# A change to a kernel

A Trainium2 kernel in raw Bass. Each change is traced through the code before it is run; then its result is given, and at the end why.

## The inputs

From the reference program:

~~~python
kernel_name = 'mk_seq_postln_d1_jaxref_r4_ed1e14'
~~~

The reference program's inputs, by name, type and shape:

~~~text
L0_attn_x: float32 [8, 512, 256]
L0_attn_Wqkv: float32 [256, 768]
L0_attn_Wout: float32 [256, 256]
L0_ffn_w1_w: float32 [1024, 256]
L0_ffn_w1_s: float32 [1024]
L0_ffn_w2_w: float32 [1024, 256]
L0_ffn_w2_s: float32 [1024]
L0_ffn_h1_w: float32 [1024, 1024]
L0_ffn_h1_s: float32 [1024]
L0_ffn_h2_w: float32 [1024, 1024]
L0_ffn_h2_s: float32 [1024]
L0_ffn_w3_w: float32 [256, 1024]
L0_ffn_w3_s: float32 [256]
~~~

## The kernel

This version passes the check below. Parts that the changes do not touch are left out, as marked.

~~~python
from contextlib import ExitStack
import numpy as np
import concourse.bass as bass
from concourse import mybir
ALU = mybir.AluOpType
ACT = mybir.ActivationFunctionType
AX = mybir.AxisListType
F32 = mybir.dt.float32
F32R = mybir.dt.float32r
U8 = mybir.dt.uint8
P = 128
NB = 8
TB = 512
NT = TB // P
D = 256
KD = D // P
H = 16
HD = D // H
HALF = HD // 2
HID = 1024
KH = HID // P
WINDOW = 128
EPS = 1e-5
GH = 4
NG = H // GH
STEPS = NG * NT
SLOT = 64
PARTS = 3 * HD
NST = 4
MASKED = 3e38
GLU_COLS = 2 * KD * P
HID_COLS = KH * P
W3_COLS = D
PACK = GLU_COLS + 2 * HID_COLS + W3_COLS
NPIECE = 4
PIECE = PACK // NPIECE
QKV_STEP = {2: 0, 5: 1, 9: 2, 12: 3}
STACK_STEP = {s: s - 5 for s in range(5, STEPS)}
LATE_STACK = {s: STEPS - 5 + s for s in range(5)}
SHARED_STEPS = (3, 4, 5, 7, 8, 9, 11, 12, 13, 15)
LAST_SHARED_STEPS = (3, 4, 5, 8, 9, 12, 13)
def shared_uses(b, s, first, flush):
    if first:
        return {7: 0, 11: 1, 15: 2}[s]
    before_block = len(SHARED_STEPS) * b - 7
    if flush:
        return before_block + LAST_SHARED_STEPS.index(s)
    return before_block + SHARED_STEPS.index(s)
def wait_count(eng, sem, count):
    if not isinstance(count, int) or count > 0:
        eng.wait_ge(sem, count)
def over_blocks(eng, block):
    block(0, 0, True, False)
    with eng.Fori(0, (NB - 2) // 2) as pair:
        for j in (1, 2):
            block(pair * 2 + j, j % 2, False, False)
    block(NB - 1, (NB - 1) % 2, False, True)
def build(nc, x, xT, wqkv, wout, wffn, s1, s2, sh1, sh2, s3, cos, sin, lower, upper, bias, ident, out):
    x_v = x.rearrange("(b t p) d -> b p t d", b=NB, t=NT)
    out_v = out.rearrange("(b t p) d -> b p t d", b=NB, t=NT)
    with ExitStack() as ctx:
        def scratch(name, shape, dt=F32):
            return nc.dram_tensor(name, shape, dt, kind="Internal").ap()
# ... lines 64 to 69 left out
        cursor = [base]
        def sb(name, shape, dt=F32):
            size = int(np.prod(shape[1:])) * (1 if dt == U8 else 4)
            at = cursor[0]
            cursor[0] += (size + 31) // 32 * 32
            return nc.alloc_sbuf_tensor_at(name, shape, dt, offset=at)
        def bank(name):
            return ctx.enter_context(nc.psum_tensor(name, [P, 512], F32))
        def sem(name):
            return ctx.enter_context(nc.semaphore(name))
# ... lines 80 to 99 left out
        merged_s = [sb(f"merged_s{i}", [P, GH, P]) for i in range(2)]
        low = [sb(f"low{i}", [P, GH]) for i in range(2)]
        prob = [sb(f"prob{i}", [P, GH, P]) for i in range(2)]
        probT = [sb(f"probT{i}", [P, GH, 2 * P]) for i in range(2)]
        headT = sb("headT", [P, TB])
        denom = sb("denom", [P, NT, GH])
        att = sb("att", [P, NT, D])
        attT_hi, attT_lo = sb("attT_hi", [P, KD, TB], F32R), sb("attT_lo", [P, KD, TB], F32R)
        res = sb("res", [P, NT, D])
        x1T_s = sb("x1T_s", [P, KD, TB])
        cos_s, sin_s, nsin_s = (sb(n, [P, NT, 2, HALF]) for n in ("cos_s", "sin_s", "nsin_s"))
        lower_s, upper_s, bias_s = (sb(n, [P, P]) for n in ("lower_s", "upper_s", "bias_s"))
        take_s = sb("take_s", [P, P], U8)
        piece = sb("piece", [P, PIECE])
        piece_hi, piece_lo = sb("piece_hi", [P, PIECE], F32R), sb("piece_lo", [P, PIECE], F32R)
        a_end = cursor[0]
        wq_f = nc.alloc_sbuf_tensor_at("wq_f", [P, KD, 3 * D], F32, offset=a_end)
        wo_f = nc.alloc_sbuf_tensor_at("wo_f", [P, KD, D], F32, offset=a_end + 4 * KD * 3 * D)
        a_end += 4 * KD * 4 * D
        cursor[0] = phase_base
        wh2_hi = sb("wh2_hi", [P, KH, HID_COLS], F32R)
        bc_base = cursor[0]
# ... lines 122 to 133 left out
        cursor[0] = bc_base
        wh2_lo = sb("wh2_lo", [P, KH, HID_COLS], F32R)
        assert cursor[0] <= after_glu
        cursor[0] = after_glu
# ... lines 138 to 140 left out
        cursor[0] = after_h1w
        w3_hi, w3_lo = sb("w3_hi", [P, KH, D], F32R), sb("w3_lo", [P, KH, D], F32R)
        assert cursor[0] <= after_bx
        cursor[0] = after_bx
# ... lines 145 to 157 left out
        ps_probT, ps_head, ps_shared = banks[5], banks[6], banks[7]
        SETUP_BANKS = (ps_stack, ps_head)
# ... lines 160 to 162 left out
        N_CONST = 12
        const_in = sem("const_in")
# ... lines 165 to 172 left out
        stack_hi, stack_hi2, stack_lo = sem("stack_hi"), sem("stack_hi2"), sem("stack_lo")
        stackT_done, stackT_read = sem("stackT_done"), sem("stackT_read")
        score_done, copied, merged, low_ready = sem("score_done"), sem("copied"), sem("merged"), sem("low_ready")
        exp_done, probT_done, probT_read = sem("exp_done"), sem("probT_done"), sem("probT_read")
        head_done, head_read = sem("head_done"), sem("head_read")
        shared_done, shared_read, shared_hi = sem("shared_done"), sem("shared_read"), sem("shared_hi")
        denom_ready = sem("denom_ready")
        stats_ready, mean_ready, rstd_step, rstd_ready = (
            sem("stats_ready"), sem("mean_ready"), sem("rstd_step"), sem("rstd_ready"))
        x1_ready, x1_out, x1T_out = sem("x1_ready"), sem("x1_out"), sem("x1T_out")
# ... lines 183 to 202 left out
        def _(sp):
# ... lines 204 to 207 left out
            for dst, src in ((ident_s, ident), (cos_s, cos), (sin_s, sin[0]), (nsin_s, sin[1]), (lower_s, lower),
                             (upper_s, upper), (bias_s, bias), (s1_s, s1), (s2_s, s2),
                             (sh1_s, sh1), (sh2_s, sh2), (s3_s, s3)):
                sp.dma_start(dst[:], src).then_inc(const_in, 16)
            def results(b, flush):
                sp.wait_ge(x1_ready, 2 * b + 2)
                sp.dma_start(x1_d[b], res[:]).then_inc(x1_out, 16)
                sp.wait_ge(shared_read, shared_uses(b + 1, 13, False, flush) + 1)
                sp.dma_start(x1T_d[b], x1T_s[:]).then_inc(x1T_out, 16)
            def store_piece(b, q):
                sp.wait_ge(piece_lo_ready, NPIECE * b + q + 1)
                sp.dma_start(w_hi_d[b, :, q * PIECE:(q + 1) * PIECE], piece_hi[:].bitcast(F32)).then_inc(piece_out, 16)
                sp.dma_start(w_lo_d[b, :, q * PIECE:(q + 1) * PIECE], piece_lo[:].bitcast(F32)).then_inc(piece_out, 16)
            def phase_a(b, par, first, last):
                if not last:
                    sp.wait_ge(xT_ready, b + 1)
                    sp.dma_start(xT_s[:], xT[b + 1]).then_inc(xT_in, 16)
                wait_count(sp, x_in, 16 * b)
                sp.dma_start(x_s[par][:], x_v[b]).then_inc(x_in, 16)
                for q in range(NPIECE):
                    if q:
                        store_piece(b, q - 1)
                    elif not first:
                        store_piece(b - 1, NPIECE - 1)
                    sp.dma_start(piece[:], wffn[b, :, q * PIECE:(q + 1) * PIECE]).then_inc(piece_in, 16)
                if not first:
                    results(b - 1, False)
# ... lines 235 to 272 left out
            def load_h1(b, k):
                wait_count(sp, h1_split, KH * b + k - 3)
                sp.dma_start(h1_in[k % 4][:], h1_d[b, :, k, :]).then_inc(h1_in_s[k % 4], 16)
            def results_c(b):
                sp.wait_ge(y_ready, 2 * (b + 1))
                sp.dma_start(out_v[b], y_s[:]).then_inc(y_out, 16)
# ... lines 279 to 293 left out
        def _(pe):
            def qkv(b, t, kc):
                if t == 0:
                    pe.wait_ge(xT_ready, b + 1)
                if kc == 0:
                    wait_count(pe, qk_read, NT * b + t)
                    wait_count(pe, v_read, NT * b + t)
                if True:
                    xh = xT_hi[:, kc, t * P:(t + 1) * P]
                    xl = xT_lo[:, kc, t * P:(t + 1) * P]
                    for n, (a, w) in enumerate(((xh, wq_hi), (xh, wq_lo), (xl, wq_hi))):
                        first, last = kc == 0 and n == 0, kc == KD - 1 and n == 2
                        pe.matmul(ps_qk[:, :], a, w[:, kc, 0:2 * D], start=first, stop=last)
                        mm = pe.matmul(ps_v[:, 0:D], a, w[:, kc, 2 * D:3 * D], start=first, stop=last)
                if kc == KD - 1:
                    mm.then_inc(qkv_done, 1)
            def stack_transpose(b, g, in_turn=(ps_stack,)):
                t, part = g // NST, g % NST
                wait_count(pe, stackT_read, STEPS * b + g + 1 - len(in_turn))
                dst = in_turn[g % len(in_turn)][:, :].bitcast(F32R)
                pe.wait_ge(stack_lo, 2 * (NT * b + t + 1))
                pe.wait_ge(stack_hi2, 2 * (NT * b + t + 1))
                flat = stack[t % 2][:].rearrange("p h s d -> p (h s d)")
                at = (part % 2) * H * SLOT + (part // 2) * 4 * P
                for j in range(4):
                    mm = pe.transpose(dst[:, j * P:(j + 1) * P], flat[:, at + j * P:at + (j + 1) * P],
                                      ident_r[:, :])
                mm.then_inc(stackT_done, 1)
# ... lines 322 to 337 left out
                        if j == 1:
                            mm.then_inc(score_done, 1)
            def prob_transpose(b, s):
                wait_count(pe, probT_read, STEPS * b + s)
                pe.wait_ge(exp_done, STEPS * b + s + 1)
                for c in range(GH):
                    mm = pe.transpose(ps_probT[:, c * P:(c + 1) * P], prob[s % 2][:, c, :], ident_s[:, :])
                mm.then_inc(probT_done, 1)
            def weigh(b, par, s, j):
                hg = s // NT
                if j == 0:
                    wait_count(pe, head_read, NG * b + hg)
                n = 2 * P if j < NT - 1 else P
                for c in range(GH):
                    mm = pe.matmul(ps_head[32 * c:32 * c + 32, j * P:j * P + n], v_s[par][:, j, hg * GH + c, :],
                                   probT[j % 2][:, c, 0:n], start=(j == 0), stop=(j == NT - 1),
                                   skip_group_check=True)
                mm.then_inc(head_done, 1)
            def weigh_behind(b, par, s):
                i = s % NT
                if i >= 1:
                    pe.wait_ge(probT_read, STEPS * b + s + 1)
                    weigh(b, par, s, i - 1)
                if i == NT - 1:
                    weigh(b, par, s, i)
            def to_tokens(b, hg, no):
                pe.wait_ge(head_read, NG * b + hg + 1)
                wait_count(pe, shared_read, no)
                for t in range(NT):
                    mm = pe.transpose(ps_shared[:, t * P:(t + 1) * P], headT[:, t * P:(t + 1) * P], ident_s[:, :])
                mm.then_inc(shared_done, 1)
            def turn(src, kc, no):
                pe.wait_ge(shared_read, no)
                for t in range(NT):
                    mm = pe.transpose(ps_shared[:, t * P:(t + 1) * P], src[:, t, kc * P:(kc + 1) * P], ident_s[:, :])
                mm.then_inc(shared_done, 1)
            def project(pair, no):
                pe.wait_ge(shared_read, no)
                n = 0
                for u in range(2):
                    t = 2 * pair + u
                    for kc in range(KD):
                        ah, al = (a[:, kc, t * P:(t + 1) * P] for a in (attT_hi, attT_lo))
                        for a, w in ((ah, wo_hi), (ah, wo_lo), (al, wo_hi)):
                            mm = pe.matmul(ps_shared[:, u * D:(u + 1) * D], a, w[:, kc, :], start=(n == 0),
                                           stop=(n % 6 == 5), skip_group_check=True)
                            n += 1
                mm.then_inc(shared_done, 1)
            def shared(b, s, first, flush):
                if s not in SHARED_STEPS or (first and s not in (7, 11, 15)) or (flush and s not in LAST_SHARED_STEPS):
                    return
                no = shared_uses(b, s, first, flush)
                if s % 4 == 3:
                    if s == 3:
                        to_tokens(b - 1, NG - 1, no)
                    else:
                        to_tokens(b, s // 4 - 1, no)
                elif s in (4, 5):
                    turn(att, s - 4, no)
                elif s in (8, 9):
                    project(s - 8, no)
                else:
                    pe.wait_ge(x1_ready, 2 * b)
                    turn(res, s - 12, no)
            def phase_a(b, par, first, last):
                for s in range(STEPS):
                    scores(b, par, s)
                    if s in STACK_STEP and not last:
                        stack_transpose(b + 1, STACK_STEP[s])
                    if s in LATE_STACK:
                        stack_transpose(b, LATE_STACK[s])
                    for kc in range(KD):
                        if s + 1 - kc in QKV_STEP and not last:
                            qkv(b + 1, QKV_STEP[s + 1 - kc], kc)
                    if s >= 3:
                        weigh_behind(b, par, s - 3)
                    elif not first:
                        weigh_behind(b - 1, 1 - par, s - 3 + STEPS)
                    if s >= 2:
                        prob_transpose(b, s - 2)
                    elif not first:
                        prob_transpose(b - 1, s - 2 + STEPS)
                    shared(b, s, first, False)
# ... lines 421 to 428 left out
                    stack_transpose(0, g, SETUP_BANKS)
            pe.wait_ge(wattn_split, 3)
            over_blocks(pe, phase_a)
            for s in range(14):
                if s < 3:
                    weigh_behind(NB - 1, 1, s - 3 + STEPS)
                if s < 2:
                    prob_transpose(NB - 1, s - 2 + STEPS)
                shared(NB, s, False, True)
            pe.wait_ge(shared_read, shared_uses(NB, 13, False, True) + 1)
            def split_products(acc, w_hi, w_lo, a_hi, a_lo, start, stop):
                pe.matmul(acc, w_hi, a_hi, start=start, stop=False)
                pe.matmul(acc, w_hi, a_lo, start=False, stop=False)
                return pe.matmul(acc, w_lo, a_hi, start=False, stop=stop)
# ... lines 443 to 513 left out
        def _(act):
            def split_x(b):
                act.wait_ge(xT_in, 16 * (b + 1))
                wait_count(act, qkv_done, NT * b)
                act.activation(xT_hi[:], xT_s[:], ACT.Copy).then_inc(xT_hi_ready, 1)
            def stage_v(b, par, t):
                act.wait_ge(qkv_done, NT * b + t + 1)
                wait_count(act, head_done, STEPS * (b - 1))
                act.activation(v_s[par][:, t, :, 0:HD], ps_v[:, 0:D].rearrange("p (h d) -> p h d", d=HD),
                               ACT.Copy).then_inc(v_read, 1)
            def stage_hi(b, t):
                act.wait_ge(rope_sum, NT * b + t + 1)
                wait_count(act, stackT_done, NST * (NT * b + t - 1))
                st = stack[t % 2]
                src = qk_s[t % 2][:].rearrange("p (h d) -> p h d", d=HD)
                act.activation(st[:, :, 0, :], src, ACT.Copy).then_inc(stack_hi, 1)
                act.activation(st[:, 0:H, 1, :], src[:, 0:H, :], ACT.Copy).then_inc(stack_hi2, 1)
                act.activation(st[:, H:2 * H, 2, :], src[:, H:2 * H, :], ACT.Copy).then_inc(stack_hi2, 1)
            def stack_out(b, par, g, in_turn=(ps_stack,)):
                t, part = g // NST, g % NST
                dst = (qT, kT)[part % 2][par]
                act.wait_ge(stackT_done, NST * NT * b + g + 1)
                if g == 0:
                    wait_count(act, score_done, 2 * STEPS * (b - 1))
                act.activation(dst[:, 4 * (part // 2):4 * (part // 2) + 4, t * P:(t + 1) * P],
                               in_turn[g % len(in_turn)][:, :].rearrange("p (j n) -> p j n", n=P), ACT.Copy).then_inc(stackT_read, 1)
            def copy_scores(b, s):
                for r in range(2):
                    act.wait_ge(score_done, 2 * (STEPS * b + s) + r + 1)
                    wait_count(act, exp_done, STEPS * b + s - 1)
                    act.activation(merged_s[s % 2][:, r::2, :],
                                   ps_score[r][:, :].rearrange("p (h n) -> p h n", h=2)[:, :, P:2 * P],
                                   ACT.Copy).then_inc(copied, 1)
            def exponentials(b, s):
                act.wait_ge(low_ready, STEPS * b + s + 1)
                wait_count(act, probT_done, STEPS * b + s - 1)
                for c in range(GH):
                    a = act.activation(prob[s % 2][:, c, :], merged_s[s % 2][:, c, :], ACT.Exp,
                                       bias=low[s % 2][:, c:c + 1], scale=-1.0)
                a.then_inc(exp_done, 1)
            def head_out(b, hg, turned):
                act.wait_ge(head_done, STEPS * b + NT * hg + NT)
                wait_count(act, shared_done, turned)
                act.activation(headT[:, :], ps_head[:, :], ACT.Copy).then_inc(head_read, 1)
            def shared(b, s, first, flush):
                if first or s not in (4, 5, 12, 13):
                    return
                act.wait_ge(shared_done, shared_uses(b, s, first, flush) + 1)
                if s in (4, 5):
                    act.activation(attT_hi[:, s - 4, :], ps_shared[:, :], ACT.Copy).then_inc(shared_hi, 1)
                else:
                    if s == 12:
                        act.wait_ge(x1T_out, 16 * b)
                    act.activation(x1T_s[:, s - 12, :], ps_shared[:, :], ACT.Copy).then_inc(shared_read, 1)
            def phase_a(b, par, first, last):
                for s in range(STEPS):
                    if s % NT:
                        copy_scores(b, s)
                    if s:
                        exponentials(b, s - 1)
                    elif not first:
                        exponentials(b - 1, STEPS - 1)
                    if s == 0 and not last:
                        split_x(b + 1)
                    if s in STACK_STEP and not last:
                        stack_out(b + 1, 1 - par, STACK_STEP[s])
                    if s in LATE_STACK:
                        stack_out(b, par, LATE_STACK[s])
                    if s - 1 in QKV_STEP and not last:
                        stage_v(b + 1, 1 - par, QKV_STEP[s - 1])
                        stage_hi(b + 1, QKV_STEP[s - 1])
                    if s % NT == 2:
                        if s >= 6:
                            head_out(b, s // NT - 1, 0 if first and s == 6 else shared_uses(b, s - 3, first, False) + 1)
                        elif not first:
                            head_out(b - 1, NG - 1, shared_uses(b - 1, 15, False, False) + 1)
                    shared(b, s, first, False)
            act.wait_ge(wattn_in[0], 16)
            act.activation(wq_hi[:, 0], wq_f[:, 0], ACT.Copy).then_inc(wattn_hi, 1)
            split_x(0)
            act.wait_ge(wattn_in[1], 16)
# ... lines 595 to 600 left out
                    stack_out(0, 0, g, SETUP_BANKS)
                stage_hi(0, t)
            over_blocks(act, phase_a)
            exponentials(NB - 1, STEPS - 1)
            for s in range(14):
                if s == 2:
                    head_out(NB - 1, NG - 1, shared_uses(NB - 1, 15, False, False) + 1)
                shared(NB, s, False, True)
            def split_bx(b):
                act.wait_ge(bx_in, 16 * (b + 1))
                wait_count(act, up_done, KH * b)
                act.activation(bx_hi[:], bx_s[:], ACT.Copy).then_inc(bx_hi_ready, 1)
# ... lines 613 to 664 left out
        def _(dve):
# ... lines 666 to 674 left out
            def rope(b, t):
                dve.wait_ge(qkv_done, NT * b + t + 1)
                wait_count(dve, rope_sum, NT * b + t)
                x4 = ps_qk[:, :].rearrange("p (q h d) -> p q h d", q=2, d=HD)
                b4 = rope_b[:].rearrange("p (q h d) -> p q h d", q=2, d=HD)
                a3 = rope_a[:].rearrange("p (q g e) -> p q g e", q=2, e=HALF)
                x3 = ps_qk[:, :].rearrange("p (q g e) -> p q g e", q=2, e=HALF)
                dve.tensor_tensor(a3, x3, cos_s[:, t].unsqueeze(2).broadcast_to([P, 2, 2 * H, HALF]),
                                  ALU.mult).then_inc(rope_terms, 1)
                dve.tensor_tensor(b4[:, :, :, 0:HALF], x4[:, :, :, HALF:HD],
                                  nsin_s[:, t].unsqueeze(2).broadcast_to([P, 2, H, HALF]),
                                  ALU.mult).then_inc(rope_terms, 1)
                dve.tensor_tensor(b4[:, :, :, HALF:HD], x4[:, :, :, 0:HALF],
                                  sin_s[:, t].unsqueeze(2).broadcast_to([P, 2, H, HALF]),
                                  ALU.mult).then_inc(qk_read, 1)
            def merge(b, s):
                for r in range(2):
                    dst = merged_s[s % 2][:, r::2, :]
                    src = ps_score[r][:, :].rearrange("p (h n) -> p h n", h=2)[:, :, 0:P]
                    if s % NT == 0:
                        dve.wait_ge(score_done, 2 * (STEPS * b + s) + r + 1)
                        wait_count(dve, exp_done, STEPS * b + s - 1)
                        dve.tensor_tensor(dst, src, bias_s[:].unsqueeze(1).broadcast_to([P, 2, P]),
                                          ALU.add).then_inc(merged, 1)
                    else:
                        dve.wait_ge(copied, 2 * (NT - 1) * (NG * b + s // NT) + 2 * (s % NT - 1) + r + 1)
                        dve.nop(nofuse=True)
                        dve.copy_predicated(dst, take_s[:].unsqueeze(1).broadcast_to([P, 2, P]),
                                            src).then_inc(merged, 1)
                dve.wait_ge(merged, 2 * (STEPS * b + s) + 2)
                wait_count(dve, exp_done, STEPS * b + s - 1)
                dve.tensor_reduce(low[s % 2][:], merged_s[s % 2][:], AX.X, ALU.min).then_inc(low_ready, 1)
            def probs_out(b, s):
                i = s % NT
                src = ps_probT[:, :].rearrange("p (c n) -> p c n", n=P)
                dve.wait_ge(probT_done, STEPS * b + s + 1)
                wait_count(dve, head_done, STEPS * b + s - 1)
                op = dve.tensor_tensor(probT[i % 2][:, :, 0:P], src,
                                       lower_s[:].unsqueeze(1).broadcast_to([P, GH, P]), ALU.mult)
                if i:
                    op = dve.tensor_tensor(probT[(i - 1) % 2][:, :, P:2 * P], src,
                                           upper_s[:].unsqueeze(1).broadcast_to([P, GH, P]), ALU.mult)
                op.then_inc(probT_read, 1)
            def normalise(b, hg, no):
                dve.wait_ge(shared_done, no + 1)
                sums = ps_shared[:, :].rearrange("p (t c e) -> p t c e", c=GH, e=2 * HD)
                dve.reciprocal(denom[:], sums[:, :, :, HD]).then_inc(denom_ready, 1)
                dve.wait_ge(denom_ready, NG * b + hg + 1)
                dst = att[:].rearrange("p t (g c d) -> p t g c d", g=NG, d=HD)[:, :, hg]
                dve.tensor_tensor(dst, sums[:, :, :, 0:HD], denom[:].unsqueeze(3).broadcast_to([P, NT, GH, HD]),
                                  ALU.mult).then_inc(shared_read, 1)
            def residual(b, par, pair, no):
                dve.wait_ge(shared_done, no + 1)
                if pair == 0:
                    dve.wait_ge(x_in, 16 * (b + 1))
                    dve.wait_ge(x1_out, 16 * (b + 1))
                r = res[:, 2 * pair:2 * pair + 2, :]
                dve.tensor_tensor(r, ps_shared[:, :].rearrange("p (t d) -> p t d", t=2),
                                  x_s[par][:, 2 * pair:2 * pair + 2, :], ALU.add).then_inc(shared_read, 1)
                dve.wait_ge(shared_read, no + 1)
                statistics(res, pair, b, stats_ready, mean_ready)
# ... lines 736 to 742 left out
            def normed(src, dst, pair, b, rstd_sem, ready):
                dve.wait_ge(rstd_sem, 2 * b + pair + 1)
                for u in range(2):
                    t = 2 * pair + u
                    op = dve.tensor_scalar(dst[:, t, :], src[:, t, :], meanvar[:, t, 0:1], rstd[:, t:t + 1],
                                           ALU.subtract, ALU.mult)
                op.then_inc(ready, 1)
            def shared(b, par, s, first, flush):
                if s not in SHARED_STEPS or (first and s not in (7, 11, 15)) or (flush and s not in LAST_SHARED_STEPS):
                    return
                no = shared_uses(b, s, first, flush)
                if s == 3:
                    normalise(b - 1, NG - 1, no)
                elif s % 4 == 3:
                    normalise(b, s // 4 - 1, no)
                elif s in (4, 5):
                    dve.wait_ge(shared_hi, KD * (b - 1) + s - 3)
                    dve.tensor_tensor(attT_lo[:, s - 4, :], ps_shared[:, :], attT_hi[:, s - 4, :].bitcast(F32),
                                      ALU.subtract).then_inc(shared_read, 1)
                elif s in (8, 9):
                    residual(b - 1, 1 - par, s - 8, no)
            def phase_a(b, par, first, last):
                for s in range(STEPS):
                    merge(b, s)
                    if s >= 2:
                        probs_out(b, s - 2)
                    elif not first:
                        probs_out(b - 1, s - 2 + STEPS)
                    if s in (10, 11) and not first:
                        normed(res, res, s - 10, b - 1, rstd_ready, x1_ready)
                    if s in QKV_STEP and not last:
                        rope(b + 1, QKV_STEP[s])
                    shared(b, par, s, first, False)
            for kc in range(KD):
                dve.wait_ge(wattn_hi, kc + 1)
                dve.tensor_tensor(wq_lo[:, kc], wq_f[:, kc], wq_hi[:, kc].bitcast(F32),
                                  ALU.subtract).then_inc(wattn_split, 1)
            dve.wait_ge(wattn_hi, 3)
            dve.tensor_tensor(wo_lo[:], wo_f[:], wo_hi[:].bitcast(F32), ALU.subtract).then_inc(wattn_split, 1)
            for t in range(NT):
                rope(0, t)
            over_blocks(dve, phase_a)
            for s in range(14):
                if s < 2:
                    probs_out(NB - 1, s - 2 + STEPS)
                if s in (10, 11):
                    normed(res, res, s - 10, NB - 1, rstd_ready, x1_ready)
                shared(NB, 0, s, False, True)
            def split_bx(b):
                dve.wait_ge(bx_hi_ready, b + 1)
                dve.tensor_tensor(bx_lo[:], bx_s[:], bx_hi[:].bitcast(F32), ALU.subtract).then_inc(bx_ready, 1)
# ... lines 794 to 846 left out
        def _(pool):
            def split_x(b):
                pool.wait_ge(xT_hi_ready, b + 1)
                pool.tensor_tensor(xT_lo[:], xT_s[:], xT_hi[:].bitcast(F32), ALU.subtract).then_inc(xT_ready, 1)
            def rotate(b, t):
                pool.wait_ge(rope_terms, 2 * (NT * b + t + 1))
                pool.wait_ge(qk_read, NT * b + t + 1)
                wait_count(pool, stack_hi2, 2 * (NT * b + t - 1))
                wait_count(pool, stack_lo, 2 * (NT * b + t - 1))
                pool.tensor_tensor(qk_s[t % 2][:], rope_a[:], rope_b[:], ALU.add).then_inc(rope_sum, 1)
            def stack_low(b, t):
                st = stack[t % 2]
                src = qk_s[t % 2][:].rearrange("p (h d) -> p h d", d=HD)
                pool.wait_ge(stack_hi, NT * b + t + 1)
                pool.tensor_tensor(st[:, 0:H, 2, :], src[:, 0:H, :], st[:, 0:H, 0, :].bitcast(F32),
                                   ALU.subtract).then_inc(stack_lo, 1)
                pool.tensor_tensor(st[:, H:2 * H, 1, :], src[:, H:2 * H, :], st[:, H:2 * H, 0, :].bitcast(F32),
                                   ALU.subtract).then_inc(stack_lo, 1)
            def split_piece(b, q):
                pool.wait_ge(piece_in, 16 * (NPIECE * b + q + 1))
                wait_count(pool, piece_out, 32 * (NPIECE * b + q))
                pool.nop(nofuse=True)
                pool.tensor_scalar(piece_hi[:], piece[:], 1.0, 1.0, ALU.mult, ALU.mult).then_inc(piece_hi_ready, 1)
                pool.wait_ge(piece_hi_ready, NPIECE * b + q + 1)
                pool.tensor_tensor(piece_lo[:], piece[:], piece_hi[:].bitcast(F32),
                                   ALU.subtract).then_inc(piece_lo_ready, 1)
            def inverse_deviation(b, pair, mean_sem, step, ready):
                n = 5 * (2 * b + pair)
                ab = slice(2 * pair, 2 * pair + 2)
                v, y, t, r = vareps[:, ab], rstd0[:, ab], rsq[:, ab], rstd[:, ab]
                pool.wait_ge(mean_sem, 2 * (2 * b + pair) + 2)
                pool.nop(nofuse=True)
                pool.tensor_scalar(v, meanvar[:, ab, 1], EPS, None, ALU.add).then_inc(step, 1)
                pool.wait_ge(step, n + 1)
                pool.tensor_tensor(y, v, neg_half[:, ab], ALU.pow).then_inc(step, 1)
                pool.wait_ge(step, n + 2)
                pool.tensor_tensor(t, y, y, ALU.mult).then_inc(step, 1)
                pool.wait_ge(step, n + 3)
                pool.tensor_tensor(t, t, v, ALU.mult).then_inc(step, 1)
                pool.wait_ge(step, n + 4)
                pool.nop(nofuse=True)
                pool.tensor_scalar(t, t, -0.5, 1.5, ALU.mult, ALU.add).then_inc(step, 1)
                pool.wait_ge(step, n + 5)
                pool.tensor_tensor(r, y, t, ALU.mult).then_inc(ready, 1)
            def phase_a(b, par, first, last):
                if not last:
                    split_x(b + 1)
                for t in range(NT):
                    if t == 2 and not first:
                        for pair in range(2):
                            inverse_deviation(b - 1, pair, mean_ready, rstd_step, rstd_ready)
                    if not last:
                        rotate(b + 1, t)
                        stack_low(b + 1, t)
                    split_piece(b, t)
            split_x(0)
            for t in range(NT):
                rotate(0, t)
                stack_low(0, t)
            over_blocks(pool, phase_a)
            for pair in range(2):
                inverse_deviation(NB - 1, pair, mean_ready, rstd_step, rstd_ready)
            with pool.Fori(0, NB) as b:
                for pair in range(2):
# ... lines 911 to 927 left out
def kernel(**inputs):
# ... lines 929 to 932 left out
    def chunks(w, k):
        return w.reshape(-1, P, k, P).transpose(0, 3, 2, 1)
# ... lines 935 to 950 left out
    for name, array in arrays.items():
        array = np.ascontiguousarray(array)
        feed[f"in_{name}"] = array
        args[name] = nc.dram_tensor(f"in_{name}", array.shape, mybir.dt.from_np(array.dtype), kind="ExternalInput").ap()
    out = nc.dram_tensor("out_0", (NB * TB, D), F32, kind="ExternalOutput").ap()
# ... lines 956 to 959 left out
~~~

## The check

Each version is built for the chip and then run in the instruction-level simulator with its race detector on. The run must end, and the outputs must be finite and agree with the reference within bounds. A version can fail by a data race, a semaphore race, a deadlock, NaN or inf, wrong values, a read of memory that it has not written, or a refusal by the build. The simulator fills memory that was never written with NaN and refuses most reads of bytes that still belong to an earlier tile.

## Change 1, to the kernel above

~~~diff
--- before.py
+++ after.py
@@ -34,18 +34,24 @@
 PACK = GLU_COLS + 2 * HID_COLS + W3_COLS
 NPIECE = 4
 PIECE = PACK // NPIECE
-QKV_STEP = {2: 0, 5: 1, 9: 2, 12: 3}
+QKV_STEP = {2: 0, 5: 1, 8: 2, 11: 3}
 STACK_STEP = {s: s - 5 for s in range(5, STEPS)}
 LATE_STACK = {s: STEPS - 5 + s for s in range(5)}
-SHARED_STEPS = (3, 4, 5, 7, 8, 9, 11, 12, 13, 15)
-LAST_SHARED_STEPS = (3, 4, 5, 8, 9, 12, 13)
+SHARED_STEPS = (0, 4, 5, 6, 8, 9, 10, 12, 13, 14)
+FIRST_SHARED_STEPS = (8, 12)
+FLUSH_SHARED_STEPS = (0, 4, 5, 6, 9, 10, 13, 14)
+FLUSH_STEPS = 15
+TO_TOKENS = {0: (-1, 2), 4: (-1, 3), 8: (0, 0), 12: (0, 1)}
+PIECE_STEP = {1: 0, 5: 1, 8: 2, 12: 3}
 def shared_uses(b, s, first, flush):
     if first:
-        return {7: 0, 11: 1, 15: 2}[s]
-    before_block = len(SHARED_STEPS) * b - 7
-    if flush:
-        return before_block + LAST_SHARED_STEPS.index(s)
-    return before_block + SHARED_STEPS.index(s)
+        return FIRST_SHARED_STEPS.index(s)
+    before_block = len(SHARED_STEPS) * (b - 1) + len(FIRST_SHARED_STEPS)
+    return before_block + (FLUSH_SHARED_STEPS if flush else SHARED_STEPS).index(s)
+def uses_shared(s, first, flush):
+    return s in (FIRST_SHARED_STEPS if first else FLUSH_SHARED_STEPS if flush else SHARED_STEPS)
+def uppers(b, s):
+    return (NT - 1) * (NG * b + s // NT) + s % NT
 def wait_count(eng, sem, count):
     if not isinstance(count, int) or count > 0:
         eng.wait_ge(sem, count)
@@ -100,7 +106,10 @@
         merged_s = [sb(f"merged_s{i}", [P, GH, P]) for i in range(2)]
         low = [sb(f"low{i}", [P, GH]) for i in range(2)]
         prob = [sb(f"prob{i}", [P, GH, P]) for i in range(2)]
-        probT = [sb(f"probT{i}", [P, GH, 2 * P]) for i in range(2)]
+        turned = [sb(f"turned{i}", [P, GH, P]) for i in range(2)]
+        wq_f = nc.alloc_sbuf_tensor_at("wq_f", [P, KD, 3 * D], F32, offset=cursor[0])
+        wo_f = nc.alloc_sbuf_tensor_at("wo_f", [P, KD, D], F32, offset=cursor[0] + 4 * KD * 3 * D)
+        probT = [sb(f"probT{j}", [P, GH, 2 * P]) for j in range(NT)]
         headT = sb("headT", [P, TB])
         denom = sb("denom", [P, NT, GH])
         att = sb("att", [P, NT, D])
@@ -113,9 +122,6 @@
         piece = sb("piece", [P, PIECE])
         piece_hi, piece_lo = sb("piece_hi", [P, PIECE], F32R), sb("piece_lo", [P, PIECE], F32R)
         a_end = cursor[0]
-        wq_f = nc.alloc_sbuf_tensor_at("wq_f", [P, KD, 3 * D], F32, offset=a_end)
-        wo_f = nc.alloc_sbuf_tensor_at("wo_f", [P, KD, D], F32, offset=a_end + 4 * KD * 3 * D)
-        a_end += 4 * KD * 4 * D
         cursor[0] = phase_base
         wh2_hi = sb("wh2_hi", [P, KH, HID_COLS], F32R)
         bc_base = cursor[0]
@@ -173,7 +179,8 @@
         stack_hi, stack_hi2, stack_lo = sem("stack_hi"), sem("stack_hi2"), sem("stack_lo")
         stackT_done, stackT_read = sem("stackT_done"), sem("stackT_read")
         score_done, copied, merged, low_ready = sem("score_done"), sem("copied"), sem("merged"), sem("low_ready")
-        exp_done, probT_done, probT_read = sem("exp_done"), sem("probT_done"), sem("probT_read")
+        exp_done, probT_done, turned_ready = sem("exp_done"), sem("probT_done"), sem("turned_ready")
+        lower_ready, upper_ready = sem("lower_ready"), sem("upper_ready")
         head_done, head_read = sem("head_done"), sem("head_read")
         shared_done, shared_read, shared_hi = sem("shared_done"), sem("shared_read"), sem("shared_hi")
         denom_ready = sem("denom_ready")
@@ -212,7 +219,7 @@
             def results(b, flush):
                 sp.wait_ge(x1_ready, 2 * b + 2)
                 sp.dma_start(x1_d[b], res[:]).then_inc(x1_out, 16)
-                sp.wait_ge(shared_read, shared_uses(b + 1, 13, False, flush) + 1)
+                sp.wait_ge(shared_read, shared_uses(b + 1, 14, False, flush) + 1)
                 sp.dma_start(x1T_d[b], x1T_s[:]).then_inc(x1T_out, 16)
             def store_piece(b, q):
                 sp.wait_ge(piece_lo_ready, NPIECE * b + q + 1)
@@ -338,7 +345,7 @@
                         if j == 1:
                             mm.then_inc(score_done, 1)
             def prob_transpose(b, s):
-                wait_count(pe, probT_read, STEPS * b + s)
+                wait_count(pe, turned_ready, STEPS * b + s)
                 pe.wait_ge(exp_done, STEPS * b + s + 1)
                 for c in range(GH):
                     mm = pe.transpose(ps_probT[:, c * P:(c + 1) * P], prob[s % 2][:, c, :], ident_s[:, :])
@@ -350,15 +357,17 @@
                 n = 2 * P if j < NT - 1 else P
                 for c in range(GH):
                     mm = pe.matmul(ps_head[32 * c:32 * c + 32, j * P:j * P + n], v_s[par][:, j, hg * GH + c, :],
-                                   probT[j % 2][:, c, 0:n], start=(j == 0), stop=(j == NT - 1),
+                                   probT[j][:, c, 0:n], start=(j == 0), stop=(j == NT - 1),
                                    skip_group_check=True)
                 mm.then_inc(head_done, 1)
             def weigh_behind(b, par, s):
                 i = s % NT
                 if i >= 1:
-                    pe.wait_ge(probT_read, STEPS * b + s + 1)
+                    pe.wait_ge(lower_ready, STEPS * b + s)
+                    pe.wait_ge(upper_ready, uppers(b, s))
                     weigh(b, par, s, i - 1)
                 if i == NT - 1:
+                    pe.wait_ge(lower_ready, STEPS * b + s + 1)
                     weigh(b, par, s, i)
             def to_tokens(b, hg, no):
                 pe.wait_ge(head_read, NG * b + hg + 1)
@@ -384,21 +393,20 @@
                             n += 1
                 mm.then_inc(shared_done, 1)
             def shared(b, s, first, flush):
-                if s not in SHARED_STEPS or (first and s not in (7, 11, 15)) or (flush and s not in LAST_SHARED_STEPS):
+                if not uses_shared(s, first, flush):
                     return
                 no = shared_uses(b, s, first, flush)
-                if s % 4 == 3:
-                    if s == 3:
-                        to_tokens(b - 1, NG - 1, no)
-                    else:
-                        to_tokens(b, s // 4 - 1, no)
-                elif s in (4, 5):
-                    turn(att, s - 4, no)
-                elif s in (8, 9):
-                    project(s - 8, no)
+                if s in TO_TOKENS:
+                    back, hg = TO_TOKENS[s]
+                    to_tokens(b + back, hg, no)
+                elif s in (5, 6):
+                    turn(att, s - 5, no)
+                elif s in (9, 10):
+                    project(s - 9, no)
                 else:
-                    pe.wait_ge(x1_ready, 2 * b)
-                    turn(res, s - 12, no)
+                    if s == 13:
+                        pe.wait_ge(x1_ready, 2 * b)
+                    turn(res, s - 13, no)
             def phase_a(b, par, first, last):
                 for s in range(STEPS):
                     scores(b, par, s)
@@ -409,10 +417,10 @@
                     for kc in range(KD):
                         if s + 1 - kc in QKV_STEP and not last:
                             qkv(b + 1, QKV_STEP[s + 1 - kc], kc)
-                    if s >= 3:
-                        weigh_behind(b, par, s - 3)
+                    if s >= 4:
+                        weigh_behind(b, par, s - 4)
                     elif not first:
-                        weigh_behind(b - 1, 1 - par, s - 3 + STEPS)
+                        weigh_behind(b - 1, 1 - par, s - 4 + STEPS)
                     if s >= 2:
                         prob_transpose(b, s - 2)
                     elif not first:
@@ -429,13 +437,13 @@
                     stack_transpose(0, g, SETUP_BANKS)
             pe.wait_ge(wattn_split, 3)
             over_blocks(pe, phase_a)
-            for s in range(14):
-                if s < 3:
-                    weigh_behind(NB - 1, 1, s - 3 + STEPS)
+            for s in range(FLUSH_STEPS):
+                if s < 4:
+                    weigh_behind(NB - 1, 1, s - 4 + STEPS)
                 if s < 2:
                     prob_transpose(NB - 1, s - 2 + STEPS)
                 shared(NB, s, False, True)
-            pe.wait_ge(shared_read, shared_uses(NB, 13, False, True) + 1)
+            pe.wait_ge(shared_read, shared_uses(NB, 14, False, True) + 1)
             def split_products(acc, w_hi, w_lo, a_hi, a_lo, start, stop):
                 pe.matmul(acc, w_hi, a_hi, start=start, stop=False)
                 pe.matmul(acc, w_hi, a_lo, start=False, stop=False)
@@ -518,7 +526,7 @@
                 act.activation(xT_hi[:], xT_s[:], ACT.Copy).then_inc(xT_hi_ready, 1)
             def stage_v(b, par, t):
                 act.wait_ge(qkv_done, NT * b + t + 1)
-                wait_count(act, head_done, STEPS * (b - 1))
+                wait_count(act, head_done, STEPS * (b - 1) - NT + t + 1)
                 act.activation(v_s[par][:, t, :, 0:HD], ps_v[:, 0:D].rearrange("p (h d) -> p h d", d=HD),
                                ACT.Copy).then_inc(v_read, 1)
             def stage_hi(b, t):
@@ -551,42 +559,54 @@
                     a = act.activation(prob[s % 2][:, c, :], merged_s[s % 2][:, c, :], ACT.Exp,
                                        bias=low[s % 2][:, c:c + 1], scale=-1.0)
                 a.then_inc(exp_done, 1)
-            def head_out(b, hg, turned):
+            def turned_out(b, s):
+                act.wait_ge(probT_done, STEPS * b + s + 1)
+                wait_count(act, lower_ready, STEPS * b + s - 1)
+                wait_count(act, upper_ready, uppers(b, s - 2))
+                act.activation(turned[s % 2][:].rearrange("p c n -> p (c n)"), ps_probT[:, :],
+                               ACT.Copy).then_inc(turned_ready, 1)
+            def head_out(b, hg, to_tokens_done):
                 act.wait_ge(head_done, STEPS * b + NT * hg + NT)
-                wait_count(act, shared_done, turned)
+                wait_count(act, shared_done, to_tokens_done)
                 act.activation(headT[:, :], ps_head[:, :], ACT.Copy).then_inc(head_read, 1)
             def shared(b, s, first, flush):
-                if first or s not in (4, 5, 12, 13):
+                if first or s not in (5, 6, 13, 14):
                     return
                 act.wait_ge(shared_done, shared_uses(b, s, first, flush) + 1)
-                if s in (4, 5):
-                    act.activation(attT_hi[:, s - 4, :], ps_shared[:, :], ACT.Copy).then_inc(shared_hi, 1)
+                if s in (5, 6):
+                    act.activation(attT_hi[:, s - 5, :], ps_shared[:, :], ACT.Copy).then_inc(shared_hi, 1)
                 else:
-                    if s == 12:
+                    if s == 13:
                         act.wait_ge(x1T_out, 16 * b)
-                    act.activation(x1T_s[:, s - 12, :], ps_shared[:, :], ACT.Copy).then_inc(shared_read, 1)
+                    act.activation(x1T_s[:, s - 13, :], ps_shared[:, :], ACT.Copy).then_inc(shared_read, 1)
             def phase_a(b, par, first, last):
                 for s in range(STEPS):
+                    if s == 0 and not last:
+                        split_x(b + 1)
                     if s % NT:
                         copy_scores(b, s)
-                    if s:
+                    if s >= 1:
                         exponentials(b, s - 1)
                     elif not first:
-                        exponentials(b - 1, STEPS - 1)
-                    if s == 0 and not last:
-                        split_x(b + 1)
+                        exponentials(b - 1, s - 1 + STEPS)
+                    if s >= 2:
+                        turned_out(b, s - 2)
+                    elif not first:
+                        turned_out(b - 1, s - 2 + STEPS)
                     if s in STACK_STEP and not last:
                         stack_out(b + 1, 1 - par, STACK_STEP[s])
                     if s in LATE_STACK:
                         stack_out(b, par, LATE_STACK[s])
-                    if s - 1 in QKV_STEP and not last:
-                        stage_v(b + 1, 1 - par, QKV_STEP[s - 1])
-                        stage_hi(b + 1, QKV_STEP[s - 1])
-                    if s % NT == 2:
-                        if s >= 6:
-                            head_out(b, s // NT - 1, 0 if first and s == 6 else shared_uses(b, s - 3, first, False) + 1)
+                    if s in QKV_STEP and not last:
+                        stage_v(b + 1, 1 - par, QKV_STEP[s])
+                    if s - 2 in QKV_STEP and not last:
+                        stage_hi(b + 1, QKV_STEP[s - 2])
+                    if s % NT == 3:
+                        done = 0 if first and s <= 7 else shared_uses(b, s - 3, first, False) + 1
+                        if s > 3:
+                            head_out(b, s // NT - 1, done)
                         elif not first:
-                            head_out(b - 1, NG - 1, shared_uses(b - 1, 15, False, False) + 1)
+                            head_out(b - 1, NG - 1, done)
                     shared(b, s, first, False)
             act.wait_ge(wattn_in[0], 16)
             act.activation(wq_hi[:, 0], wq_f[:, 0], ACT.Copy).then_inc(wattn_hi, 1)
@@ -601,10 +621,13 @@
                     stack_out(0, 0, g, SETUP_BANKS)
                 stage_hi(0, t)
             over_blocks(act, phase_a)
-            exponentials(NB - 1, STEPS - 1)
-            for s in range(14):
-                if s == 2:
-                    head_out(NB - 1, NG - 1, shared_uses(NB - 1, 15, False, False) + 1)
+            for s in range(FLUSH_STEPS):
+                if s == 0:
+                    exponentials(NB - 1, STEPS - 1)
+                if s < 2:
+                    turned_out(NB - 1, s - 2 + STEPS)
+                if s == 3:
+                    head_out(NB - 1, NG - 1, shared_uses(NB, 0, False, True) + 1)
                 shared(NB, s, False, True)
             def split_bx(b):
                 act.wait_ge(bx_in, 16 * (b + 1))
@@ -704,17 +727,11 @@
                 dve.wait_ge(merged, 2 * (STEPS * b + s) + 2)
                 wait_count(dve, exp_done, STEPS * b + s - 1)
                 dve.tensor_reduce(low[s % 2][:], merged_s[s % 2][:], AX.X, ALU.min).then_inc(low_ready, 1)
-            def probs_out(b, s):
-                i = s % NT
-                src = ps_probT[:, :].rearrange("p (c n) -> p c n", n=P)
-                dve.wait_ge(probT_done, STEPS * b + s + 1)
-                wait_count(dve, head_done, STEPS * b + s - 1)
-                op = dve.tensor_tensor(probT[i % 2][:, :, 0:P], src,
-                                       lower_s[:].unsqueeze(1).broadcast_to([P, GH, P]), ALU.mult)
-                if i:
-                    op = dve.tensor_tensor(probT[(i - 1) % 2][:, :, P:2 * P], src,
-                                           upper_s[:].unsqueeze(1).broadcast_to([P, GH, P]), ALU.mult)
-                op.then_inc(probT_read, 1)
+            def lower_probs(b, s):
+                dve.wait_ge(turned_ready, STEPS * b + s + 1)
+                wait_count(dve, head_done, STEPS * b + s - NT + 1)
+                dve.tensor_tensor(probT[s % NT][:, :, 0:P], turned[s % 2][:],
+                                  lower_s[:].unsqueeze(1).broadcast_to([P, GH, P]), ALU.mult).then_inc(lower_ready, 1)
             def normalise(b, hg, no):
                 dve.wait_ge(shared_done, no + 1)
                 sums = ps_shared[:, :].rearrange("p (t c e) -> p t c e", c=GH, e=2 * HD)
@@ -748,30 +765,29 @@
                                            ALU.subtract, ALU.mult)
                 op.then_inc(ready, 1)
             def shared(b, par, s, first, flush):
-                if s not in SHARED_STEPS or (first and s not in (7, 11, 15)) or (flush and s not in LAST_SHARED_STEPS):
+                if not uses_shared(s, first, flush):
                     return
                 no = shared_uses(b, s, first, flush)
-                if s == 3:
-                    normalise(b - 1, NG - 1, no)
-                elif s % 4 == 3:
-                    normalise(b, s // 4 - 1, no)
-                elif s in (4, 5):
-                    dve.wait_ge(shared_hi, KD * (b - 1) + s - 3)
-                    dve.tensor_tensor(attT_lo[:, s - 4, :], ps_shared[:, :], attT_hi[:, s - 4, :].bitcast(F32),
+                if s in TO_TOKENS:
+                    back, hg = TO_TOKENS[s]
+                    normalise(b + back, hg, no)
+                elif s in (5, 6):
+                    dve.wait_ge(shared_hi, KD * (b - 1) + s - 4)
+                    dve.tensor_tensor(attT_lo[:, s - 5, :], ps_shared[:, :], attT_hi[:, s - 5, :].bitcast(F32),
                                       ALU.subtract).then_inc(shared_read, 1)
-                elif s in (8, 9):
-                    residual(b - 1, 1 - par, s - 8, no)
+                elif s in (9, 10):
+                    residual(b - 1, 1 - par, s - 9, no)
             def phase_a(b, par, first, last):
                 for s in range(STEPS):
                     merge(b, s)
-                    if s >= 2:
-                        probs_out(b, s - 2)
+                    if s >= 3:
+                        lower_probs(b, s - 3)
                     elif not first:
-                        probs_out(b - 1, s - 2 + STEPS)
-                    if s in (10, 11) and not first:
-                        normed(res, res, s - 10, b - 1, rstd_ready, x1_ready)
-                    if s in QKV_STEP and not last:
-                        rope(b + 1, QKV_STEP[s])
+                        lower_probs(b - 1, s - 3 + STEPS)
+                    if s in (11, 12) and not first:
+                        normed(res, res, s - 11, b - 1, rstd_ready, x1_ready)
+                    if s - 1 in QKV_STEP and not last:
+                        rope(b + 1, QKV_STEP[s - 1])
                     shared(b, par, s, first, False)
             for kc in range(KD):
                 dve.wait_ge(wattn_hi, kc + 1)
@@ -782,11 +798,11 @@
             for t in range(NT):
                 rope(0, t)
             over_blocks(dve, phase_a)
-            for s in range(14):
-                if s < 2:
-                    probs_out(NB - 1, s - 2 + STEPS)
-                if s in (10, 11):
-                    normed(res, res, s - 10, NB - 1, rstd_ready, x1_ready)
+            for s in range(FLUSH_STEPS):
+                if s < 3:
+                    lower_probs(NB - 1, s - 3 + STEPS)
+                if s in (11, 12):
+                    normed(res, res, s - 11, NB - 1, rstd_ready, x1_ready)
                 shared(NB, 0, s, False, True)
             def split_bx(b):
                 dve.wait_ge(bx_hi_ready, b + 1)
@@ -854,6 +870,13 @@
                 wait_count(pool, stack_hi2, 2 * (NT * b + t - 1))
                 wait_count(pool, stack_lo, 2 * (NT * b + t - 1))
                 pool.tensor_tensor(qk_s[t % 2][:], rope_a[:], rope_b[:], ALU.add).then_inc(rope_sum, 1)
+            def upper_probs(b, s):
+                if s % NT == 0:
+                    return
+                pool.wait_ge(turned_ready, STEPS * b + s + 1)
+                wait_count(pool, head_done, STEPS * b + s - NT)
+                pool.tensor_tensor(probT[s % NT - 1][:, :, P:2 * P], turned[s % 2][:],
+                                   upper_s[:].unsqueeze(1).broadcast_to([P, GH, P]), ALU.mult).then_inc(upper_ready, 1)
             def stack_low(b, t):
                 st = stack[t % 2]
                 src = qk_s[t % 2][:].rearrange("p (h d) -> p h d", d=HD)
@@ -889,21 +912,29 @@
                 pool.wait_ge(step, n + 5)
                 pool.tensor_tensor(r, y, t, ALU.mult).then_inc(ready, 1)
             def phase_a(b, par, first, last):
-                if not last:
-                    split_x(b + 1)
-                for t in range(NT):
-                    if t == 2 and not first:
-                        for pair in range(2):
-                            inverse_deviation(b - 1, pair, mean_ready, rstd_step, rstd_ready)
-                    if not last:
-                        rotate(b + 1, t)
-                        stack_low(b + 1, t)
-                    split_piece(b, t)
+                for s in range(STEPS):
+                    if s == 0 and not last:
+                        split_x(b + 1)
+                    if s >= 3:
+                        upper_probs(b, s - 3)
+                    elif not first:
+                        upper_probs(b - 1, s - 3 + STEPS)
+                    if s in (10, 11) and not first:
+                        inverse_deviation(b - 1, s - 10, mean_ready, rstd_step, rstd_ready)
+                    if s - 1 in QKV_STEP and not last:
+                        rotate(b + 1, QKV_STEP[s - 1])
+                    if s - 2 in QKV_STEP and not last:
+                        stack_low(b + 1, QKV_STEP[s - 2])
+                    if s in PIECE_STEP:
+                        split_piece(b, PIECE_STEP[s])
             split_x(0)
             for t in range(NT):
                 rotate(0, t)
                 stack_low(0, t)
+            pool.wait_ge(const_in, 16 * N_CONST)
             over_blocks(pool, phase_a)
+            for s in range(3):
+                upper_probs(NB - 1, s - 3 + STEPS)
             for pair in range(2):
                 inverse_deviation(NB - 1, pair, mean_ready, rstd_step, rstd_ready)
             with pool.Fori(0, NB) as b:
~~~

### Trace

1. The hunks in order.
 - Constants: `QKV_STEP` becomes {2:0, 5:1, 8:2, 11:3}. `SHARED_STEPS` becomes (0,4,5,6,8,9,10,12,13,14), with separate first and flush lists. `TO_TOKENS`, `PIECE_STEP` and `uppers` are new.
 - SBUF: two `turned` buffers of 2048 B are added, `probT` grows from 2 to 4 buffers of 4096 B, and `wq_f`/`wo_f` now overlay `probT`.
 - Semaphores: `probT_read` goes; `turned_ready`, `lower_ready` and `upper_ready` come.
 - SP: `results` waits on use 14.
 - PE: `prob_transpose` waits on `turned_ready`, `weigh` reads `probT[j]`, `weigh_behind` lags 4 steps, and the shared steps move.
 - ACT: the `stage_v` wait changes, `turned_out` is new, and `head_out` moves to `s % NT == 3`.
 - DVE: `lower_probs` at lag 3; `normed` one step later, and `rope` one step later behind `QKV_STEP`.
 - Pool: `upper_probs` is new and `phase_a` is rewritten by step.

2. Numbering of the shared bank. Block 0 has uses 0 and 1 (s = 8, 12). Block 1 starts at 10*0+2 = 2 and ends at 11; block 2 starts at 12. The flush starts at 10*7+2 = 72 and ends at 79. The uses are contiguous. Each adds one `shared_read`: `normalise` one, the `attT_lo` subtract one, `residual` one, the `x1T_s` copy one. DVE and ACT both increment it, but each later use opens only after PE's `wait_ge(shared_read, no)`, so no two increments compete.

3. Do head groups reach the right use? `weigh_behind(b, s-4)` finishes group 0 at PE step 7. `head_out(b,0)` is ACT step 7 and `to_tokens(b,0)` PE step 8. Group 2 finishes at step 15 and is used at next step 0; group 3 at next step 3, used at step 4. `headT` reuse: `head_out` at 7 waits for use 4, 11 for use 8, 15 for use 12, 3 for use 0. In block 0, s = 7 takes 0, and s = 11 waits for `shared_uses(0,8)+1` = 1. `denom_ready` counts 4b+hg+1 follow the same order. All four hand-offs match.

4. `turned` reuse. `turned_out(b,s)` overwrites the buffer of s-2. It waits `lower_ready` >= 16b+s-1, which covers lower(s-2). For b=1, s=0, `uppers(1,-2)` = 3*(4-1)+2 = 11, and block 0 has 11 uppers through s=14. For b=1, s=5: 3*4+3 = 15, through s=3. For b=0, s=0 it is -1 and is skipped. Both readers are covered. PE overwrites `ps_probT` only after `turned_ready` 16b+s, so ACT's read cannot meet PE's write in that bank.

5. `probT` reads. `weigh` j reads `probT[j]` columns 0:2P. With s=5, j=0: `lower_ready` >= 16b+5 covers lower(4); `upper_ready` >= 3*(4b+1)+1 covers upper(5). With s=7 and j=2, `lower_ready` >= 7 covers lower(6), and the uppers include upper(7). j=3 reads only 0:P after `lower_ready` >= 16b+8. Every byte read has been written.

6. `probT` overwrites. lower(s) waits `head_done` 16b+s-3. For s=5 that is 2, which is j=1 of group 0, the last reader of `probT[1]`. upper(5) writes the upper half of `probT[0]` and waits 16b+1, which is j=0. For s=4, lower waits 1, again j=0. The two halves are disjoint, so DVE and Pool need no order with each other.

7. Does the overlay destroy weights? `wq_f` is 6144 B and `wo_f` 2048 B, 8192 in all: exactly `probT[0]` and `probT[1]`. The first lower(0) is on DVE, after its own subtracts read both. The first Pool write waits `turned_ready`, behind `probT_done`, and PE passed `pe.wait_ge(wattn_split, 3)` first. ACT's reads precede `wattn_hi`, on which DVE waits. The overlay is ordered by `wattn_split`.

8. `v_s` overwrite. `stage_v(b+1,t)` waits `head_done` 16b-4+t+1. For b=1, t=0 that is 13, which is group 3 j=0 of block 0; t=3 needs 16. PE reaches 13 at step 1, and ACT asks at step 2. The tightened count names the last reader of `v_s[:, t]`, and cannot stall.

9. Could the new steps deadlock? PE kc=0 runs at 1,4,7,10 and kc=1 at 2,5,8,11. `stage_v` is ACT 2,5,8,11; `rope` is DVE 3,6,9,12; `rotate` is Pool 3,6,9,12; `stage_hi` and `stack_low` are at 4,7,10,13. Stack transposes for t=0 start at PE 5, t=1 at 9, t=2 at 13, t=3 at next step 1: each later. `stage_hi` t=2 at 10 needs t=0 transposes (8); t=3 at 13 needs t=1 (12). qkv t=1 at PE 4 needs `qk_read` from DVE 3. No wait points forward.

10. The probability path: ACT step s waits for PE's transpose s-2 of that step, and PE before it waits on lower(s-4) and upper(s-4), done at DVE and Pool step s-1, which need ACT step s-2 at latest. Pool step 0 `split_x(b+1)` needs ACT `split_x`, now first in the step. This cycle is open.

11. Layer norm: `residual` DVE 9,10; `inverse_deviation` Pool 10,11; `normed` DVE 11,12; `turn(res)` PE 13,14. The wait on `x1_ready` at s=13 is the full 2b, so dropping it at 14 loses nothing. `residual(b-1)` waits `x1_out` 16b, while earlier results give 16(b-1); the unchanged constant implies a setup increment in lines left out. Attention: `turn(att)` at 5,6 follows `normalise` of group 3 at 4; `shared_hi` 2(b-1)+s-4 gives 1 and 2.

12. SP and pieces. Pool splits at 1,5,8,12. SP needs only piece 2 (Pool 8) before `results(b-1)`, which needs `normed` (DVE 12) and use 14. Piece 3 is stored in the next block. This closes.

13. Flush. PE s=0..3 weighs s=12..15; transposes 14,15 run at 0,1; ACT turns them at 0,1; DVE lowers 13..15 at 0..2; Pool does the same uppers. `head_out` at 3 precedes `to_tokens(7,3)` at 4. SP and PE both end on use 14. Complete.

14. Operand rules: the Trainium skill's page "PSUM — Partial Sum Buffer" states that GpSimd cannot touch PSUM. `upper_probs` reads `turned` and `upper_s`, both SBUF, and `pool.wait_ge(const_in, 16 * N_CONST)` covers `upper_s`. ACT reads PSUM legally.

15. Space: phase A grows by 4096+8192-8192 = 4096 B. The total cannot be formed, since allocation lines are left out; a limit near is a residual risk. Whether the omitted DVE setup touches `probT` is also unseen.

16. No fault is found in the printed lines. The riskiest new access is Pool's write into `probT[0]` over the staged weights, and later over data PE may still read. It is closed by `pe.wait_ge(wattn_split, 3)` and by `wait_count(pool, head_done, STEPS * b + s - NT)`. The forecast is a pass.

Verdict before the run: it passes the check (chance of passing: 83 in 100).

### Result

The version passed the check.

## Why change 1 passed

A near version deadlocked:

~~~text
DeadlockException: Deadlock detected!
simulate(): machine quiescent with 24 timeline(s) still parked — deadlock:
  core 0 I-182: parked on SemWait { wait: SyncWait { sync_type: semaphore, id: 145, ant_name: Some("piece_lo_ready"), wait_mode: sem_ge_imm, wait_value: Some(2), wait_reg: None }, receive_overhead_ns: 0 }
  core 0 I-5343: parked on SemWait { wait: SyncWait { sync_type: semaphore, id: 126, ant_name: Some("probT_done"), wait_mode: sem_ge_imm, wait_value: Some(2), wait_reg: None }, receive_overhead_ns: 8 }
[cut]
~~~

From that version to this one:

~~~diff
--- before.py
+++ after.py
@@ -35,5 +35,5 @@
 NPIECE = 4
 PIECE = PACK // NPIECE
-QKV_STEP = {1: 0, 4: 1, 8: 2, 11: 3}
+QKV_STEP = {2: 0, 5: 1, 8: 2, 11: 3}
 STACK_STEP = {s: s - 5 for s in range(5, STEPS)}
 LATE_STACK = {s: STEPS - 5 + s for s in range(5)}
@@ -598,8 +598,8 @@
                     if s in LATE_STACK:
                         stack_out(b, par, LATE_STACK[s])
+                    if s in QKV_STEP and not last:
+                        stage_v(b + 1, 1 - par, QKV_STEP[s])
                     if s - 2 in QKV_STEP and not last:
-                        stage_v(b + 1, 1 - par, QKV_STEP[s - 2])
-                    if s - 3 in QKV_STEP and not last:
-                        stage_hi(b + 1, QKV_STEP[s - 3])
+                        stage_hi(b + 1, QKV_STEP[s - 2])
                     if s % NT == 3:
                         done = 0 if first and s <= 7 else shared_uses(b, s - 3, first, False) + 1
@@ -922,8 +922,8 @@
                     if s in (10, 11) and not first:
                         inverse_deviation(b - 1, s - 10, mean_ready, rstd_step, rstd_ready)
+                    if s - 1 in QKV_STEP and not last:
+                        rotate(b + 1, QKV_STEP[s - 1])
                     if s - 2 in QKV_STEP and not last:
-                        rotate(b + 1, QKV_STEP[s - 2])
-                    if s - 3 in QKV_STEP and not last:
-                        stack_low(b + 1, QKV_STEP[s - 3])
+                        stack_low(b + 1, QKV_STEP[s - 2])
                     if s in PIECE_STEP:
                         split_piece(b, PIECE_STEP[s])
~~~

The easiest place to break is the loop between the QKV matmuls and the probability turn. At PE step `s`, `qkv` stands before `prob_transpose(b, s - 2)`. At ACT step `s`, `turned_out(b, s - 2)` waits for that transpose and stands before `stage_v`. For `kc == 0`, `qkv` waits on `v_read`, which only `stage_v` raises.

In the near version tile 1's `kc == 0` runs at PE step 3, and `stage_v` for tile 0 at ACT step 1+2 = 3. PE waits for `v_read` 5. ACT is held in `turned_out(0, 1)` on `probT_done` 2, exactly the printed wait of I-5343, and PE issues that transpose only after `qkv`. The `piece_lo_ready` 2 wait of I-182 is likely a consequence. The PE wait is not in the uncut text, so that half rests on the code.

`if s in QKV_STEP and not last:` before `stage_v` keeps it right. Tile 0 is staged at ACT step 2 and needed at PE step 4; later pairs are 5 for 7 and 8 for 10. `rope` at DVE 3, 6 and 9 also precedes PE 4, 7 and 10. The new start steps alone would not help: spacing 3 with a lag of 2 meets the same step (not run).

The deciding rule comes from the code: a wait must not need work queued behind its own waiter.

On a chip. No chip run of this version is shown, and a pass in the simulator leaves that open.

The trace in hindsight. The forecast was right. Step 9 decided it, with correct steps, but of the waits in `qkv` it checked only `qk_read` and never named `v_read` against `probT_done`, the pair in the near deadlock; its reasons close that risk only in part.

Step 10 is false in "which need ACT step s-2 at latest": DVE step s-1 begins with `merge`, which, when (s-1) % 4 is not 0, waits on `copied` from ACT step s-1. That copy stands first among ACT's waits on this path, so the loop stays open.

The passing build settles the space doubt of step 15. The pass also settles, for the simulator, the left-out setup increment of `x1_out` in step 11 and the unseen DVE setup in step 15. Both steps rested on left-out lines.

To carry over. When a software pipeline's stages are re-timed across in-order queues, place every consumer's wait beside the step and the position within the step of its producer, and check each semaphore the consumer waits on, here `v_read` as well as `qk_read`.
